# A change to a kernel

A Trainium2 kernel in raw Bass. Each change is traced through the code before it is run; then its result is given, and at the end why.

## The inputs

The reference program's inputs, by name, type and shape:

~~~text
x: float32 [100000, 64]
src: int32 [50000]
dst: int32 [50000]
edge_attr_32: float32 [50000, 32]
edge_type_16: int32 [50000]
L0_gnn_W: float32 [64, 64]
L0_gnn_b: float32 [64]
L1_gnn_We: float32 [32, 64]
L1_gnn_be: float32 [64]
L1_gnn_W1: float32 [64, 64]
L1_gnn_b1: float32 [64]
L1_gnn_W2: float32 [64, 64]
L1_gnn_b2: float32 [64]
L1_gnn_eps_gin: float32 []
L1_gnn_gamma: float32 [64]
L1_gnn_beta: float32 [64]
L2_gnn_W: float32 [64, 64]
L2_gnn_b: float32 [64]
L3_gnn_relation_weight: float32 [16, 64, 64]
L3_gnn_relation_embed: float32 [16, 64]
L3_gnn_W1: float32 [64, 64]
L3_gnn_W2: float32 [64, 64]
~~~

## The kernel

This version passes the check below. Parts that the changes do not touch are left out, as marked.

~~~python
import concourse.bass as bass
from concourse import mybir
from contextlib import ExitStack
P = 128
N, E, D, ED, R = 100000, 50000, 64, 32, 16
NI = 28
NBLK = 28
BLK = P * NI
NPAD = NBLK * BLK
J = 14
NG = 28
GE = P * J
EPAD = NG * GE
EF = EPAD // P
W = NI * D
GW = J * D
TABLE = NG * J
# ... lines 18 to 22 left out
QUARTERS = ((0, 512), (512, 512), (1024, 512), (1536, 256))
# ... lines 24 to 30 left out
SLOTS = 4
PHASES = [("degree", 7), ("stats0", 7), ("norm0", 7), ("edge0", 7), ("node0", 7), ("edge1", 7), ("node1", 7),
          ("edge2", 7), ("node2", 7), ("logits", 14), ("edge3", 7), ("node3", 7)]
AT_PRODUCT, AT_SUM, AT_LOGIT, AT_TURN = 3, 5, 8, 9
def mask_no(turn, r):
    return (turn // 2) * MASKS + (turn % 2) * (R + 1) + r + 1
class Signal:
    def __init__(self, sem, bodies, unit=1):
        self.sem, self.bodies, self.unit, self.base = sem, bodies, unit, {}
        at = 0
        for phase, trips in PHASES:
            self.base[phase] = at
            at += trips * bodies.get(phase, 0)
        self.total = at
    def value(self, phase, k, n):
        return k * (self.bodies[phase] * self.unit) + (self.base[phase] + n) * self.unit
    def end(self, phase):
        trips = dict(PHASES)[phase]
        return (self.base[phase] + trips * self.bodies[phase]) * self.unit
class Steps:
    def __init__(self, engine, sem):
        self.engine, self.sem, self.base, self.n, self.k, self.per = engine, sem, 0, 0, None, 0
    def body(self, k, per):
        self.k, self.per, self.n = k, per, 0
    def body_end(self, trips):
# ... lines 56 to 61 stand in the diff
        if self.k is None:
            self.base, self.n = self.base + 1, 0
            self.engine.wait_ge(self.sem, self.base)
        else:
            self.engine.wait_ge(self.sem, self.k * self.per + (self.base + self.n))
def gnn_kernel(nc, x, src, dst, eattr, etype, W0, b0, We, be, W1, b1, W2, b2, eps_gin, gamma, beta,
               WL2, bL2, RW, REmb, WA, WB, out):
    f32, i32 = mybir.dt.float32, mybir.dt.int32
    ALU, ACT, AX = mybir.AluOpType, mybir.ActivationFunctionType, mybir.AxisListType
    ctx = ExitStack()
    with ctx:
        ctx.enter_context(nc.allow_non_contiguous_dma(reason="64 x 64 weights are transposed while loaded"))
        def sb(name, shape, dt=f32):
            return ctx.enter_context(nc.sbuf_tensor(name, shape, dt))
        def sem(name):
            return ctx.enter_context(nc.semaphore(name))
# ... lines 78 to 101 left out
        X = [sb(f"X{i}", [P, W]) for i in range(SLOTS)]
        A = [sb(f"A{i}", [P, W]) for i in range(SLOTS)]
        H = [sb(f"H{i}", [P, W]) for i in range(SLOTS)]
        C = [sb(f"C{i}", [P, W]) for i in range(2)]
        TT = sb("TT", [P, W])
        HT = sb("HT", [P, W])
        G = [sb(f"G{i}", [P, GW]) for i in range(SLOTS)]
        GB = [sb(f"GB{i}", [P, GW]) for i in range(2)]
        ix = [sb(f"ix{i}", [P, J], i32) for i in range(SLOTS)]
        wx = [sb(f"wx{i}", [P, J], i32) for i in range(SLOTS)]
# ... lines 112 to 118 left out
        nxt_t, prv_t, typ_t = (H[1][:, i * TABLE:(i + 1) * TABLE].bitcast(i32) for i in range(3))
        widx = sb("widx", [P, TABLE], i32)
        dF = sb("dF", [P, TABLE])
        nF = sb("nF", [P, TABLE])
        pF = sb("pF", [P, TABLE])
        tmpT = sb("tmpT", [P, TABLE])
        cont = sb("cont", [P, TABLE])
        hm = sb("hm", [P, TABLE])
        ew = sb("ew", [P, TABLE])
        rden_t = sb("rden_t", [P, TABLE])
        att = sb("att", [P, TABLE])
        contF = sb("contF", [P, EF])
# ... lines 131 to 136 stand in the diff
        typr = H[2][:, 0:4 * P]
        col = sb("col", [P, 4])
        row = sb("row", [1, 4 * P])
        dinv = sb("dinv", [P, NBLK * NI])
        rdeg = sb("rdeg", [P, NBLK * NI])
        st = sb("st", [P, 12, NI])
        def stat(s, n):
            return st[:, 8 + 2 * (s % 2) + n, :]
        ident = sb("ident", [P, P])
        ones = sb("ones", [P, P])
        bd0, bd1, bd2, bdL2, bdA, bdB = (sb(n, [P, P]) for n in ("bd0", "bd1", "bd2", "bdL2", "bdA", "bdB"))
# ... lines 148 to 154 left out
        eps1 = sb("eps1", [P, 1])
# ... lines 156 to 169 left out
        dcolf, oldc, newc, same = (G[3][:, 8 * i:8 * i + w] for i, w in enumerate((1, 1, 1, 4)))
        erow = G[0][:, P:P + ED]
        ranks = H[0][:, 0:TABLE]
        cnts, sums0 = H[1][:, 0:NPAD // P], H[2][:, 0:NPAD // P]
        onesN = H[3][:, 0:NPAD // P]
        TP = [ctx.enter_context(nc.psum_tensor(f"TP{i}", [P, 512], f32)) for i in range(2)]
        MP = [ctx.enter_context(nc.psum_tensor(f"MP{i}", [P, 512], f32)) for i in range(2)]
        OP = [ctx.enter_context(nc.psum_tensor(f"OP{i}", [P, 512], f32)) for i in range(4)]
        TURN_BANKS = {"edge0": MP, "edge1": TP, "edge2": MP, "edge3": MP}
        BR0, BR2, BRL2 = (brows[0:1, P * i:P * (i + 1)] for i in range(3))
        BRE = brows[0:1, 3 * P:]
        MASKED = [C[i // 2][:, (i % 2) * GW:(i % 2 + 1) * GW] for i in range(3)]
        NODE = ("node0", "node1", "node2", "node3")
# ... lines 183 to 186 left out
        LOADS = {"stats0": 1, "norm0": 1, "node0": 3, "node1": 3, "node2": 2, "node3": 3}
        STORES = {"norm0": 1, "node0": 2, "node1": 2, "node2": 2, "node3": 1}
# ... lines 189 to 192 left out
        z_ready = signal("z_ready", {"node0": 4, "node1": 4, "node2": 4, "node3": 8})
        ROUNDS = {"node0": 16, "node1": 16, "node2": 16, "node3": 32}
        tp_full = signal("tp_full", {**ROUNDS, "logits": 8})
        tt_full = signal("tt_full", {**ROUNDS, "logits": 8})
        mp_full = signal("mp_full", {"node1": 16})
        ht_full = signal("ht_full", {"node1": 16})
        op_full = signal("op_full", ROUNDS)
        u_full = signal("u_full", {"node0": 4, "node1": 4, "node2": 4, "node3": 8})
        LN = {"stats0": 4, "node0": 4, "node1": 8, "node2": 4}
# ... lines 202 to 205 left out
        usquared = signal("usquared", {"node0": 4})
        unorm = signal("unorm", {"node0": 4})
        unorm2 = signal("unorm2", {"node0": 4})
        utanh = signal("utanh", {"node0": 4})
# ... lines 210 to 261 left out
        dve_step = sem("dve_step")
# ... lines 263 to 268 left out
        def rotate(engine, parts, steps=None):
# ... lines 270 to 272 left out
            def at(k, s, i):
                for part, lag, _ in parts:
                    if i is None:
# ... lines 276 to 290 left out
        def layer(engine, together, apart, steps=None):
            flag = engine.value_load(even[0:1, 0:1], min_val=0, max_val=1)
            start = steps.base if steps else 0
            with engine.If(flag):
                together()
            end = steps.base if steps else 0
            with engine.Else():
                if steps:
                    steps.base = start
                apart()
            assert not steps or steps.base == end, (steps.base, end)
        block = ctx.enter_context(nc.Block())
        def rows(t):
            return t[:, 0:W].rearrange("p (i d) -> p i d", d=D)
        def half_of(t, half):
            return t[:, half * W // 2:(half + 1) * W // 2]
# ... lines 307 to 312 left out
        FEED = {"stats0": [(X, x)], "norm0": [(X, x)], "node0": [(X, x), (A, agg), (H, h_even)],
                "node1": [(X, xs), (A, agg), (H, h_odd)], "node2": [(X, xs), (A, agg)],
                "node3": [(X, xs), (A, agg), (H, h_odd)]}
        DRAIN = {"norm0": [(H, h_even)], "node0": [(X, xs), (H, h_odd)], "node1": [(X, xs), (H, h_even)],
                 "node2": [(X, xs), (H, h_odd)], "node3": [(X, out)]}
        TAIL_IO = {"stats0": 16, "norm0": 32, "node0": 48, "out": 64}
        SOURCE = {"edge0": h_even, "edge1": h_odd, "edge2": h_even, "logits": h_odd}
        @block.sync
        def _(sp):
            n = [0]
            def weight(to, frm):
                sp.dma_start(to, frm).then_inc(weights_in, 16)
# ... lines 325 to 327 left out
            def copy(to, frm):
                sp.dma_start(to, frm).then_inc(copied, 16)
# ... lines 330 to 340 left out
            copy(deg_d.rearrange("(p a) o -> p (a o)", p=P), A[0][:, 0:NPAD // P])
# ... lines 342 to 345 left out
            def table(to, frm, s):
                sp.dma_start(to, frm).then_inc(s, 16)
# ... lines 348 to 358 left out
            for to, frm in ((bd0, W0), (bd1, W1), (bd2, W2)):
                for a in (0, D):
                    weight(to[a:a + D, a:a + D], frm)
            for to, frm in ((bdL2, WL2), (bdA, WA), (bdB, WB)):
                for a in (0, D):
                    weight(to[a:a + D, a:a + D], frm.rearrange("o i -> i o"))
            for a in range(4):
                weight(bdE[a * ED:(a + 1) * ED, a * D:(a + 1) * D], We)
            for to, frm, times in ((BR0, b0, 2), (BRE, be, 4), (BR2, b2, 2), (BRL2, bL2, 2)):
                for a in range(times):
                    weight(to[0:1, a * D:(a + 1) * D], frm.unsqueeze(0))
# ... lines 370 to 376 left out
            weight(eps1[:, :], eps_gin.broadcast_to([P, 1]))
# ... lines 378 to 401 left out
            def fill(k, s, i):
                sp.dma_start(node_rows(agg, k * 4 + s), A[0][:, :]).then_inc(filled, 16)
            def load_rows(buf, frm, phase, k, s, i):
                if i == NBLK - 1 and frm is x:
                    lo = (NBLK - 1) * BLK
                    sp.dma_start(buf[s][0:TAIL_P, :], x[lo:lo + TAIL_P * NI, :].rearrange("(p i) d -> p (i d)", i=NI)
                                 ).then_inc(loaded[s].sem, 16)
                    sp.dma_start(buf[s][TAIL_P:TAIL_P + 1, 0:TAIL_I * D],
                                 x[lo + TAIL_P * NI:N, :].rearrange("(p i) d -> p (i d)", i=TAIL_I)).then_inc(tail_io, 16)
                else:
                    sp.dma_start(buf[s][:, :], node_rows(frm, k * 4 + s)).then_inc(loaded[s].sem, 16)
            def load_for_stats(k, s, i):
                if i is None or i >= SLOTS:
                    sp.wait_ge(centered.sem, centered.value("stats0", k - 1, 2 * (s + 1)))
                load_rows(X, x, "stats0", k, s, i)
# ... lines 417 to 421 left out
            def load(phase, after=None):
                def part(k, s, i):
                    before = stored[s].value(phase, k, 0)
                    if i is None or i >= SLOTS:
# ... lines 426 to 435 left out
            def store(phase):
                def part(k, s, i):
                    sp.wait_ge(block_done.sem, block_done.value(phase, k, s + 1))
                    for buf, to in DRAIN[phase]:
                        if i == NBLK - 1 and to is out:
                            lo = (NBLK - 1) * BLK
                            sp.dma_start(out[lo:lo + TAIL_P * NI, :].rearrange("(p i) d -> p (i d)", i=NI), buf[s][0:TAIL_P, :]
                                         ).then_inc(stored[s].sem, 16)
                            sp.dma_start(out[lo + TAIL_P * NI:N, :].rearrange("(p i) d -> p (i d)", i=TAIL_I),
                                         buf[s][TAIL_P:TAIL_P + 1, 0:TAIL_I * D]).then_inc(tail_io, 16)
                        else:
                            sp.dma_start(node_rows(to, k * 4 + s), buf[s][:, :]).then_inc(stored[s].sem, 16)
                return part
            def attributes(k, s, i):
                if i is None or i >= 2:
# ... lines 451 to 453 left out
            def fetched(k, s, i):
                if i is None or i >= 2:
# ... lines 456 to 478 left out
            def type_load(h, g):
                by_parity = typ_jp[bass.ds(g * J, J), :].rearrange("(i a) p -> a i p", a=2)
                for a in range(2):
                    sp.dma_start(X[h][a * D:(a + 1) * D, 0:GW].rearrange("q (i p) -> q i p", p=P),
# ... lines 483 to 518 left out
        def _(pool):
            step = Steps(pool, pool_step)
            for t in (bd0, bd1, bd2, bdL2, bdA, bdB, bdE, bdR, bdM):
                step(nc.gpsimd.memset(t[:, :], 0.0))
            for t in (A[0], X[SLOTS - 1]):
# ... lines 524 to 529 left out
            step(nc.gpsimd.memset(ident[:, :], 0.0))
            step(nc.gpsimd.memset(lneps[:, :], LN_EPS))
            step(nc.gpsimd.affine_select(out=ident[:, :], in_=ident[:, :], compare_op=ALU.not_equal, fill=1.0,
                                         base=0, pattern=[[-1, P]], channel_multiplier=1))
            step(nc.gpsimd.memset(relid[:, :], -1.0))
            for a in (0, D):
                step(nc.gpsimd.iota(relid[a:a + R, :], pattern=[[0, 1]], base=0, channel_multiplier=1,
# ... lines 537 to 540 left out
            step(nc.gpsimd.iota(bounds[:, :], pattern=[[BLK, NG]], base=-BLK, channel_multiplier=0,
                                allow_small_or_imprecise_dtypes=True))
            step(nc.gpsimd.memset(ahead, 1.0))
            step(nc.gpsimd.affine_select(out=ahead, in_=ahead, compare_op=ALU.is_gt, fill=0.0, base=0,
                                         pattern=[[-1, P]], channel_multiplier=1))
            pool.sem_inc(consts, 1)
            def scatter(phase, width=D, to=agg):
                def part(k, s, i):
                    hold(pool, rows_ready.sem, rows_ready.value(phase, k, s + 1))
                    for j in range(J):
                        pool.indirect_dma_start(to, bass.IndirectOffsetOnAxis(ap=wx[s][:, j:j + 1], axis=0),
# ... lines 552 to 560 left out
            def gather(phase):
                def part(k, s, i):
                    if i is None or i >= SLOTS:
# ... lines 564 to 567 left out
            step(nc.gpsimd.partition_all_reduce(okr[:, :], ok[:, :], P, bass.bass_isa.ReduceOp.add))
# ... lines 569 to 572 left out
            with pool.If(flag):
                for to, frm in ((ea_d[0:E, :].rearrange("(a b) d -> a (b d)", a=400), eattr.rearrange("(a b) d -> a (b d)", a=400)),
                                (ea_d[E:, :].rearrange("(p a) d -> p (a d)", p=16), A[0][0:16, 0:(EPAD - E) * ED // 16])):
                    pool.dma_start(to, frm).then_inc(attributes_in, 16)
            with pool.Else():
# ... lines 578 to 580 left out
                pool.dma_start(ea_r[E:, :].rearrange("(p a) d -> p (a d)", p=16),
                               A[0][0:16, 0:(EPAD - E) * ED // 16]).then_inc(sort_load, 16)
# ... lines 583 to 606 left out
                with pool.Fori(0, TABLE) as t:
# ... lines 608 to 615 left out
                    for to, index, last, frm in ((dst_d.unsqueeze(1), pidx_front, FRONT + EPAD - 1, dcol),
                                                 (src_d.unsqueeze(1), pidx, EPAD - 1, scol),
                                                 (typ_d.unsqueeze(1), pidx, EPAD - 1, tcol), (ea_d, pidx, EPAD - 1, erow)):
                        pool.indirect_dma_start(to, bass.IndirectOffsetOnAxis(ap=index[:, 0:1], axis=0), frm[:, :], None,
# ... lines 620 to 625 left out
            for edge, before in (("edge0", "norm0"), ("edge1", "node0"), ("edge2", "node1")):
# ... lines 627 to 629 left out
            for s in range(SLOTS):
                pool.wait_ge(stored[s].sem, stored[s].end("node2"))
# ... lines 632 to 645 left out
        def _(pe):
            pe.wait_ge(weights_in, 16 * N_WEIGHTS)
            pe.wait_ge(turn_in, 1)
            nc.tensor.transpose(MP[0][0:NG, 0:P], hmc[:, :], ident[:, :])
            for a in range(4):
                h = min(P, TABLE - a * P)
                ins = nc.tensor.transpose(OP[a][0:h, 0:P], tmpT[:, a * P:a * P + h], ident[:, :])
            ins.then_inc(ready_tab, 1)
            def flat_turns(n):
                pe.wait_ge(turn_in, n)
                nc.tensor.transpose(TP[0][0:1, 0:P], col[:, 0:1], ident[:, :])
                nc.tensor.transpose(TP[0][0:1, P:2 * P], col[:, 1:2], ident[:, :]).then_inc(ready_tab, 1)
                pe.wait_ge(turn_in, n + 1)
# ... lines 659 to 670 stand in the diff
                    for c in range(0, width, P):
                        if brow is not None:
                            nc.tensor.matmul(OP[q][:, c:c + P], ones[0:1, :], brow[0:1, 0:P], start=True, stop=False)
                        ins = nc.tensor.matmul(OP[q][:, c:c + P], TT[:, lo + c:lo + c + P], bd[:, :],
# ... lines 675 to 685 stand in the diff
                    nc.tensor.matmul(MP[q % 2][:, 0:width], bd1[:, :], TT[:, lo:lo + width],
                                     start=True, stop=True).then_inc(mp_full.sem, 1)
                def product(q):
                    pe.wait_ge(ht_full.sem, ht_full.value(phase, k, 4 * r + q + 1))
                    lo, width = QUARTERS[q]
                    for c in range(0, width, P):
                        nc.tensor.matmul(OP[q][:, c:c + P], ones[0:1, :], BR2[0:1, 0:P], start=True, stop=False)
                        ins = nc.tensor.matmul(OP[q][:, c:c + P], HT[:, lo + c:lo + c + P], bd2[:, :],
# ... lines 694 to 700 stand in the diff
                        product(q - 2)
                hidden(3)
                product(2)
                product(3)
            def second_round(k, s, i):
                pe.wait_ge(z_ready.sem, z_ready.value("node3", k, 2 * s + 2))
                one_round("node3", k, 2 * s + 1, C[s % 2], bdB, None)
            def rounds(phase, beside=False):
# ... lines 709 to 715 stand in the diff
                            one_round(phase, k, s, A[s], bd0, BR0)
                        elif phase == "node1":
                            if beside:
# ... lines 719 to 725 stand in the diff
            def carries(phase):
                def part(k, s, i):
                    hold(pe, tails_ready.sem, tails_ready.value(phase, k, s + 1))
                    nc.tensor.transpose(TURN_BANKS[phase][0][0:D, 0:P], G[s][:, (J - 1) * D:J * D], ident[:, :]).then_inc(tails_turned.sem, 1)
                    hold(pe, carry_ready.sem, carry_ready.value(phase, k, s + 1))
                    nc.tensor.transpose(TURN_BANKS[phase][1][:, 0:D], ST[:, 0:P], ident[0:D, 0:D]).then_inc(carry_turned.sem, 1)
                return part
            def attributes(wait_rounds):
                def part(k, s, i):
                    pe.wait_ge(ea_loaded[s % 2].sem, ea_loaded[s % 2].value("edge1", k, s // 2 + 1))
                    if wait_rounds and (i is None or i >= 4):
                        assert LAG == 3
                        pe.wait_ge(u_full.sem, u_full.value("node1", k - 1, s + 1))
                    for a in range(4):
                        w = min(P, J * ED - a * P)
                        ins = nc.tensor.transpose(OP[0][0:w, a * P:(a + 1) * P], EAb[s % 2][:, a * P:a * P + w], ident[:, :])
                    ins.then_inc(ea_turned.sem, 1)
                    pe.wait_ge(et_full.sem, et_full.value("edge1", k, s + 1))
                    for a in range(4):
                        w = min(P, J * ED - a * P)
                        to = MP[a // 2][:, (a % 2) * 256:(a % 2) * 256 + 2 * w]
                        nc.tensor.matmul(to, ones[0:1, :], BRE[0:1, 0:2 * w], start=a % 2 == 0, stop=False)
                        nc.tensor.matmul(to, ET[0:w, a * P:(a + 1) * P], bdE[0:w, 0:2 * w], start=False, stop=False)
                return part
            def add_rows(k, s, i):
                pe.wait_ge(gathered[s].sem, gathered[s].value("edge1", k, J))
                for q, (lo, width) in enumerate(HALVES):
                    ins = nc.tensor.matmul(MP[q][:, 0:width], ident[:, :], G[s][:, lo:lo + width], start=False, stop=True)
                ins.then_inc(ea_done.sem, 1)
# ... lines 755 to 769 left out
            def transposes(k, turn):
                h, side = TURNS[turn]
                s = 2 * h + side
                pe.wait_ge(gathered[s].sem, gathered[s].value("logits", k, J))
                for q, (lo, width) in enumerate(HALVES):
                    for c in range(0, width, P):
                        ins = nc.tensor.transpose(TP[q][:, c:c + P], G[s][:, lo + c:lo + c + P], ident[:, :])
                    ins.then_inc(tp_full.sem, 1)
            def feature_sum(k, h):
                pe.wait_ge(prod_ready.sem, prod_ready.value("logits", k, h + 1))
                for i in range(J // 2):
                    ins = nc.tensor.matmul(MP[0][:, 2 * i:2 * i + 2], HT[:, i * P:(i + 1) * P], halves[:, :],
                                           start=True, stop=True)
                ins.then_inc(att_full.sem, 1)
            def logits_body(k, first, last):
                for turn, (h, side) in enumerate(TURNS):
# ... lines 786 to 789 left out
                    for r in range(R + side):
                        pe.wait_ge(masked.sem, masked.value("logits", k, mask_no(turn, r)))
                        for q, (lo, width) in enumerate(HALVES):
                            weights = bdR[:, r * P:(r + 1) * P] if r < R else bdM[:, :]
                            ins = nc.tensor.matmul(OP[2 * (1 - side) + q][:, 0:width], weights,
                                                   MASKED[(mask_no(turn, r) - 1) % 3][:, lo:lo + width],
                                                   start=r == 0, stop=r == R + side - 1)
                        ins.then_inc(mask_used.sem, 1)
                        if r == AT_SUM and side and not start:
                            feature_sum(*before)
                        if r == AT_TURN and not (last and turn == 3):
                            transposes(k if turn < 3 else k + 1, (turn + 1) % 4)
# ... lines 802 to 811 left out
            nc.tensor.transpose(MP[0][0:NG, 0:P], hmc[:, :], ident[:, :]).then_inc(ready_tab, 1)
            pe_layer(3)
        @block.scalar
        def _(act):
            act.wait_ge(consts, 1)
            act.wait_ge(weights_in, 16 * N_WEIGHTS)
            def squares(phase, k, s, nth):
                for half in range(2):
                    act.wait_ge(centered.sem, centered.value(phase, k, 2 * nth + half - 1))
                    nc.scalar.activation(half_of(H[s], half), half_of(C[s % 2], half), ACT.Square).then_inc(squared.sem, 1)
            def deviation(phase, k, s, nth):
                act.wait_ge(var_ready.sem, var_ready.value(phase, k, nth))
                nc.scalar.activation(stat(s, 1), stat(s, 0), ACT.Sqrt, scale=1.0 / D, bias=lneps[:, 0:1]).then_inc(std_ready.sem, 1)
# ... lines 825 to 840 left out
            def one_round(phase, k, r, to, order):
                base = 4 * r
                def turned(q):
                    lo, width = QUARTERS[q]
                    act.wait_ge(tp_full.sem, tp_full.value(phase, k, base + q + 1))
                    nc.scalar.activation(TT[:, lo:lo + width], TP[q % 2][:, 0:width], ACT.Copy).then_inc(tt_full.sem, 1)
                def hidden(q):
                    lo, width = QUARTERS[q]
                    act.wait_ge(mp_full.sem, mp_full.value(phase, k, base + q + 1))
                    nc.scalar.activation(HT[:, lo:lo + width], MP[q % 2][:, 0:width], ACT.Relu,
                                         bias=b1c[:, 0:1]).then_inc(ht_full.sem, 1)
                def result(q):
                    lo, width = QUARTERS[q]
                    act.wait_ge(op_full.sem, op_full.value(phase, k, base + q + 1))
                    ins = nc.scalar.activation(to[:, lo:lo + width], OP[q][:, 0:width], ACT.Copy)
                    if q == 3:
                        ins.then_inc(u_full.sem, 1)
                        if phase == "node0":
                            act.wait_ge(u_full.sem, u_full.value(phase, k, r + 1))
                for item in order:
                    {"t": turned, "h": hidden, "r": result}[item[0]](int(item[1]))
            MLP_ORDER = ("t0", "t1", "h0", "t2", "h1", "r0", "t3", "h2", "r1", "h3", "r2", "r3")
            ORDER = ("t0", "t1", "r0", "t2", "r1", "t3", "r2", "r3")
            def lengths(k, s, i):
                act.wait_ge(unorm2.sem, unorm2.value("node0", k, s + 1))
                nc.scalar.activation(st[:, 3, :], st[:, 2, :], ACT.Sqrt).then_inc(unorm.sem, 1)
                act.wait_ge(unorm.sem, unorm.value("node0", k, s + 1))
                nc.scalar.activation(st[:, 5, :], st[:, 3, :], ACT.Tanh).then_inc(utanh.sem, 1)
# ... lines 869 to 874 stand in the diff
                        one_round(phase, k, s, A[s], (MLP_ORDER if phase == "node1" else ORDER)[:5])
                return part
            def rest(phase):
                def part(k, s, i):
                    one_round(phase, k, s, A[s], (MLP_ORDER if phase == "node1" else ORDER)[5:])
                    if phase == "node0":
                        nc.scalar.activation(H[s][:, :], A[s][:, :], ACT.Square).then_inc(usquared.sem, 1)
                return part
# ... lines 883 to 907 left out
            def turned(k, turn):
                side = TURNS[turn][1]
                for q, (lo, width) in enumerate(HALVES):
                    act.wait_ge(tp_full.sem, tp_full.value("logits", k, 2 * turn + q + 1))
                    nc.scalar.activation(H[side][:, lo:lo + width], TP[q][:, 0:width], ACT.Copy).then_inc(tt_full.sem, 1)
            def logits_body(k, last):
                for turn, (h, side) in enumerate(TURNS):
                    if not (last and turn == 3):
                        turned(k if turn < 3 else k + 1, (turn + 1) % 4)
                    if side:
                        act.wait_ge(mask_used.sem, mask_used.value("logits", k, mask_no(turn, R)))
                        for q, (lo, width) in enumerate(HALVES):
                            ins = nc.scalar.activation(TT[:, lo:lo + width], OP[q][:, 0:width], ACT.Tanh)
                        ins.then_inc(tanh_done.sem, 1)
# ... lines 922 to 930 left out
            nc.scalar.activation(nF[:, :], nF[:, :], ACT.Exp)
# ... lines 932 to 934 left out
        def _(dve):
# ... lines 936 to 942 left out
            step(v.tensor_reduce(ok[:, :], f1[:, :], AX.X, ALU.min))
# ... lines 944 to 948 left out
            with dve.Else():
                sort = Steps(dve, sort_step)
                with dve.Fori(0, TABLE) as t:
# ... lines 952 to 956 left out
                    sort(v.tensor_reduce(same[:, 0:1], drowf[:, :], AX.X, ALU.add))
                    sort(v.tensor_tensor(drowf[:, :], drowf[:, :], ahead[:, :], ALU.mult))
                    sort(v.tensor_reduce(same[:, 1:2], drowf[:, :], AX.X, ALU.add))
                    sort(v.tensor_tensor(ranks[:, bass.ds(t, 1)], oldc[:, :], same[:, 1:2], ALU.add))
                    sort(v.tensor_tensor(newc[:, :], oldc[:, :], same[:, 0:1], ALU.add))
                    sort(v.tensor_tensor(same[:, 2:3], same[:, 0:1], same[:, 1:2], ALU.subtract))
                    sort(v.tensor_scalar(same[:, 2:3], same[:, 2:3], 1.5, None, ALU.is_ge))
                    sort(v.scalar_tensor_tensor(out=same[:, 3:4], in0=same[:, 2:3], scalar=SKIP, in1=dcolf[:, :],
                                                op0=ALU.mult, op1=ALU.add))
# ... lines 966 to 970 left out
                sort(v.tensor_tensor_scan(sums0[:, :], onesN[:, :], cnts[:, :], 0.0, ALU.mult, ALU.add))
# ... lines 972 to 975 left out
                sort(v.tensor_tensor_scan(row[0:1, P + 1:2 * P], onesN[0:1, 0:P - 1], row[0:1, 0:P - 1], 0.0, ALU.mult, ALU.add))
# ... lines 977 to 979 left out
                sort(v.tensor_scalar(sums0[:, :], sums0[:, :], col[:, 1:2], None, ALU.add))
                dve.sem_inc(sort_summed, 1)
                with dve.Fori(0, TABLE) as t:
                    sort.body(t, 4)
                    dve.wait_ge(sort_old, t * 16 + 16 * (TABLE + 1))
                    sort(v.tensor_tensor(same[:, 0:1], oldc[:, :], ranks[:, bass.ds(t, 1)], ALU.add))
                    sort(v.tensor_copy(pidx[:, :], same[:, 0:1]))
                    sort(v.tensor_scalar(same[:, 1:2], same[:, 0:1], float(FRONT), None, ALU.add))
# ... lines 988 to 994 left out
            def edges(t, g):
                return t[:, bass.ds(g * J, J)]
            step(v.tensor_copy(dF[:, :], dst_t[:, :]))
            step(v.tensor_copy(nF[:, :], nxt_t[:, :]))
# ... lines 999 to 1001 left out
            step(v.tensor_tensor(tmpT[:, :], dF[:, :], nF[:, :], ALU.is_equal))
            step(v.scalar_tensor_tensor(out=pF[:, :], in0=tmpT[:, :], scalar=SKIP, in1=dF[:, :], op0=ALU.mult, op1=ALU.add))
            step(v.tensor_copy(widx[:, :], pF[:, :]))
# ... lines 1005 to 1009 left out
            step(v.tensor_reduce(evenf[0:1, 0:1], evenf[0:1, 2:NG], AX.X, ALU.min))
# ... lines 1011 to 1022 left out
            def flat_scan(out_t, keep, vals, op0, op1, zero, turn_no):
                step(v.tensor_tensor_scan(out_t[:, :], keep[:, :], vals[:, :], zero, op0, op1))
                step(v.tensor_copy(col[:, 0:1], out_t[:, EF - 1:EF]))
                if op0 == ALU.add:
                    step(v.tensor_reduce(col[:, 1:2], keep[:, :], AX.X, ALU.min))
                else:
                    step(v.tensor_tensor_scan(dF[:, 0:EF], keep[:, :], keep[:, :], 1.0, ALU.mult, ALU.bypass))
# ... lines 1030 to 1032 left out
                step(v.tensor_copy(row[0:1, 0:2 * P], TP[0][0:1, 0:2 * P]))
# ... lines 1034 to 1037 left out
                step(v.tensor_copy(col[:, 2:3], TP[1][:, 0:1]))
                step(v.tensor_tensor_scan(out_t[:, :], keep[:, :], vals[:, :], col[:, 2:3], op0, op1))
            step(v.memset(f3[:, :], 1.0))
            flat_scan(f2, contF, f3, ALU.mult, ALU.add, 0.0, 2)
# ... lines 1042 to 1044 left out
                return t[:, bass.ds(b * NI, NI)]
            def center(t, s, total=None):
                total = stat(s, 0) if total is None else total
                step(v.tensor_reduce(total, rows(t), AX.X, ALU.add))
                for half in range(2):
                    lo, hi = half * NI // 2, (half + 1) * NI // 2
                    step(v.scalar_tensor_tensor(out=rows(C[s % 2])[:, lo:hi, :], in0=spread(total[:, lo:hi], NI // 2), scalar=-1.0 / D,
                                                in1=rows(t)[:, lo:hi, :], op0=ALU.mult, op1=ALU.add))
# ... lines 1053 to 1062 stand in the diff
                dve.wait_ge(std_ready.sem, std_ready.value(phase, k, nth))
                step(v.reciprocal(stat(s, 0), stat(s, 1)))
            def relu_scaled(s, scale=None):
                scale = stat(s, 0) if scale is None else scale
                step(v.scalar_tensor_tensor(out=rows(H[s]), in0=rows(C[s % 2]), scalar=0.0, in1=spread(scale, NI),
                                            op0=ALU.max, op1=ALU.mult))
            def block_ready(phase, k, s, i):
                dve.wait_ge(loaded[s].sem, loaded[s].value(phase, k, LOADS[phase]))
                if i == NBLK - 1 and phase in TAIL_IO:
                    dve.wait_ge(tail_io, TAIL_IO[phase])
            def degree(k, s, i):
                if i is None or i >= SLOTS:
                    dve.wait_ge(scattered[s].sem, scattered[s].value("degree", k, 0))
                step(v.tensor_copy(wx[s][:, :], edges(widx, k * 4 + s)))
                step(v.tensor_copy(G[s][:, 0:J], edges(rden_t, k * 4 + s)))
                dve.sem_inc(rows_ready.sem, 1)
            def stats_center(k, s, i):
                block_ready("stats0", k, s, i)
                center(X[s], s, nodes(sums_t, k * 4 + s))
            def stats_variance(k, s, i):
                variance("stats0", k, s, s + 1)
            def stats_rstd(k, s, i):
                dve.wait_ge(std_ready.sem, std_ready.value("stats0", k, s + 1))
                step(v.reciprocal(nodes(rstd_t, k * 4 + s), stat(s, 1)))
            dve.wait_ge(flat_in, 32)
            rotate(dve, [(degree, 0, 2), (stats_variance, 1, VARIANCE_STEPS), (stats_center, 0, CENTER_STEPS),
                         (stats_rstd, 1, 1)], step)
            dve.wait_ge(flat_in, 48)
            step(v.tensor_scalar(dinv[:, :], rdeg[:, :], 1.0, None, ALU.add))
            dve.sem_inc(sqrt_in, 1)
            dve.wait_ge(sqrt_out, 1)
            step(v.reciprocal(dinv[:, :], dinv[:, :]))
            step(v.tensor_scalar_max(rdeg[:, :], rdeg[:, :], 1.0))
# ... lines 1096 to 1101 stand in the diff
                step(v.scalar_tensor_tensor(out=rows(C[s % 2]), in0=spread(nodes(sums_t, k * 4 + s), NI), scalar=-1.0 / D,
                                            in1=rows(X[s]), op0=ALU.mult, op1=ALU.add))
                relu_scaled(s, nodes(rstd_t, k * 4 + s))
                dve.sem_inc(block_done.sem, 1)
            rotate(dve, [(norm0, 0, 2)], step)
            def indices(phase):
                def part(k, s, i):
                    step(v.tensor_copy(ix[s][:, :], edges(src_t, k * 4 + s)))
                    dve.sem_inc(ix_ready.sem, 1)
                return part
            def messages(phase):
                def part(k, s, i):
                    g = k * 4 + s
                    rows3 = G[s][:, :].rearrange("p (j d) -> p j d", d=D)
                    if phase == "edge1":
                        dve.wait_ge(messages_made.sem, messages_made.value(phase, k, s + 1))
                    elif phase != "edge3":
                        dve.wait_ge(gathered[s].sem, gathered[s].value(phase, k, J))
                    else:
                        if i is None or i >= SLOTS:
                            dve.wait_ge(scattered[s].sem, scattered[s].value(phase, k, 0))
                        dve.wait_ge(ea_loaded[s % 2].sem, ea_loaded[s % 2].value(phase, k, s // 2 + 1))
# ... lines 1124 to 1130 stand in the diff
                def part(k, s, i):
                    for j in range(1, J):
                        step(v.scalar_tensor_tensor(out=G[s][:, j * D:(j + 1) * D], in0=G[s][:, (j - 1) * D:j * D],
                                                    scalar=cont[:, bass.ds((k * 4 + s) * J + j, 1)], in1=G[s][:, j * D:(j + 1) * D],
                                                    op0=ALU.mult, op1=ALU.add))
                    dve.sem_inc(tails_ready.sem, 1)
                    step(v.tensor_copy(ST[:, 0:1], ST[:, P:P + 1]))
                return part
            CHAIN_STEPS = J
            def carry(phase):
                def part(k, s, i):
# ... lines 1142 to 1144 left out
                    step(v.tensor_tensor_scan(ST[:, 1:P + 1], hmT[:, bass.ds(g * P, P)], TURN_BANKS[phase][0][0:D, 0:P],
                                              ST[:, 0:1], ALU.mult, ALU.add))
# ... lines 1147 to 1149 left out
                    step(v.tensor_tensor(carried, TURN_BANKS[phase][1][:, 0:D].unsqueeze(1).broadcast_to([P, J, D]),
                                         spread(edges(hm, g), J), ALU.mult))
                    step(v.tensor_tensor(rows3, rows3, carried, ALU.add))
                    if phase == "edge3":
                        step(v.tensor_tensor(rows3, rows3, spread(edges(rden_t, g), J), ALU.mult))
                    dve.sem_inc(rows_ready.sem, 1)
                return part
            CARRY_STEPS = {"edge0": 3, "edge1": 3, "edge2": 3, "edge3": 4}
            def project_in(phase):
                def part(k, s, i):
                    b = k * 4 + s
                    block_ready(phase, k, s, i)
                    if phase == "node0":
# ... lines 1163 to 1181 stand in the diff
                        step(v.tensor_tensor(rows(A[s]), rows(A[s]), spread(st[:, 7, :], NI), ALU.mult))
                        step(v.tensor_tensor(X[s][:, :], X[s][:, :], A[s][:, :], ALU.add))
                        center(X[s], s)
                    elif phase == "node1":
                        dve.wait_ge(u_full.sem, u_full.value(phase, k, s + 1))
                        leaky(A[s], 0.2)
                        center(A[s], s)
                    elif phase == "node2":
                        dve.wait_ge(u_full.sem, u_full.value(phase, k, s + 1))
                        step(v.tensor_tensor(X[s][:, :], X[s][:, :], A[s][:, :], ALU.add))
# ... lines 1192 to 1198 stand in the diff
                        dve.sem_inc(block_done.sem, 1)
                return part
            TAKE_STEPS = {"node0": 2 + CENTER_STEPS, "node1": 1 + CENTER_STEPS, "node2": 1 + CENTER_STEPS, "node3": 4}
            def variances(phase, norms):
                return lambda k, s, i: variance(phase, k, s, norms * s + 1)
            def give_out(phase):
                def part(k, s, i):
                    if phase == "node1":
                        rstd(phase, k, s, 2 * s + 1)
                        step(v.tensor_tensor(rows(A[s]), rows(C[s % 2]), spread(stat(s, 0), NI), ALU.mult))
                        step(v.tensor_tensor(rows(A[s]), rows(A[s]), gam[:, :].unsqueeze(1).broadcast_to([P, NI, D]), ALU.mult))
                        step(v.tensor_tensor(rows(A[s]), rows(A[s]), bet[:, :].unsqueeze(1).broadcast_to([P, NI, D]), ALU.add))
                        step(v.tensor_tensor(X[s][:, :], X[s][:, :], A[s][:, :], ALU.add))
                        center(X[s], s)
# ... lines 1213 to 1219 left out
            GIVE_STEPS = {"node0": 2, "node1": 7 + CENTER_STEPS + VARIANCE_STEPS, "node2": 2}
            def lengths(k, s, i):
                dve.wait_ge(usquared.sem, usquared.value("node0", k, s + 1))
                step(v.tensor_reduce(st[:, 2, :], rows(H[s]), AX.X, ALU.add))
                step(v.tensor_scalar_max(st[:, 2, :], st[:, 2, :], MIN_NORM * MIN_NORM))
                dve.sem_inc(unorm2.sem, 1)
            def factors(k, s, i):
                dve.wait_ge(utanh.sem, utanh.value("node0", k, s + 1))
                step(v.reciprocal(st[:, 6, :], st[:, 3, :]))
                step(v.scalar_tensor_tensor(out=st[:, 7, :], in0=st[:, 5, :], scalar=MAX_NORM, in1=st[:, 6, :],
                                            op0=ALU.min, op1=ALU.mult))
            def dve_layer(n):
# ... lines 1232 to 1237 left out
                def project_part(lag):
                    return [(project_in(node), lag, PROJECT_STEPS[node])] + ([(factors, lag + 1, 2)] if n == 0 else [])
# ... lines 1240 to 1256 left out
            def pair_indices(h, g):
                step(v.tensor_copy(ix[2 * h + 1][:, :], edges(dst_t, g)))
                step(v.tensor_copy(ix[2 * h][:, :], edges(src_t, g)))
# ... lines 1260 to 1262 left out
            def product(k, h):
                dve.wait_ge(mask_used.sem, mask_used.value("logits", k, (h + 1) * MASKS))
                dve.wait_ge(tanh_done.sem, tanh_done.value("logits", k, h + 1))
                for q, (lo, width) in enumerate(HALVES):
                    step(v.tensor_tensor(HT[:, lo:lo + width], OP[2 + q][:, 0:width], TT[:, lo:lo + width], ALU.mult))
                dve.sem_inc(prod_ready.sem, 1)
            def logit(k, h):
                dve.wait_ge(att_full.sem, att_full.value("logits", k, h + 1))
                step(v.tensor_copy(edges(att, k * 2 + h), MP[0][:, 0:J]))
            def logits_body(k, first, last):
                for turn, (h, side) in enumerate(TURNS):
# ... lines 1274 to 1277 left out
                    dve.wait_ge(tt_full.sem, tt_full.value("logits", k, 2 * turn + 2))
                    for r in range(R + side):
                        nth = mask_no(turn, r)
                        if nth > 3 or not first:
                            dve.wait_ge(mask_used.sem, mask_used.value("logits", k, nth - 3))
                        to = MASKED[(nth - 1) % 3]
                        if r < R:
                            step(v.scalar_tensor_tensor(out=to, in0=X[h][:, 0:GW], scalar=float(r),
                                                        in1=H[side][:, 0:GW], op0=ALU.is_equal, op1=ALU.mult))
                        else:
                            step(v.tensor_scalar(to, X[h][:, 0:GW], relid[:, 0:1], None, ALU.is_equal))
# ... lines 1289 to 1307 left out
            step(v.tensor_scalar(nF[:, 0:EF], contF[:, :], NEG, -NEG, ALU.mult, ALU.add))
            flat_scan(f2, nF, f1, ALU.add, ALU.max, -NEG, 4)
# ... lines 1310 to 1316 left out
            step(v.tensor_tensor(contF[:, :], contF[:, :], f3[:, :], ALU.mult))
            step(v.tensor_tensor(ew[:, :], att[:, :], dF[:, :], ALU.subtract))
            step(v.tensor_tensor(nF[:, :], pF[:, :], dF[:, :], ALU.subtract))
            step(v.tensor_scalar_min(nF[:, :], nF[:, :], 0.0))
# ... lines 1321 to 1324 left out
            step(v.tensor_tensor(cont[:, :], cont[:, :], nF[:, :], ALU.mult))
            step(v.tensor_tensor(hm[:, :], hm[:, :], tmpT[:, :], ALU.mult))
            step(v.tensor_copy(hmc[:, :], view3(hm)[:, :, J - 1]))
            flat_scan(f2, contF, f1, ALU.mult, ALU.add, 0.0, 6)
# ... lines 1329 to 1358 left out
~~~

## The check

Each version is built for the chip and then run in the instruction-level simulator with its race detector on. The run must end, and the outputs must be finite and agree with the reference within bounds. A version can fail by a data race, a semaphore race, a deadlock, NaN or inf, wrong values, a read of memory that it has not written, or a refusal by the build. The simulator fills memory that was never written with NaN and refuses most reads of bytes that still belong to an earlier tile.

## Change 1, to the kernel above

~~~diff
--- before.py
+++ after.py
@@ -56,6 +56,11 @@
         assert self.n == self.per, ("instructions in a body", self.n, "said", self.per)
         self.base += trips * self.per
         self.k, self.n = None, 0
+    def also(self, instruction):
+        instruction.then_inc(self.sem, 1)
+        self.n += 1
+        if self.k is None:
+            self.base, self.n = self.base + 1, 0
     def __call__(self, instruction):
         instruction.then_inc(self.sem, 1)
         self.n += 1
@@ -131,6 +136,7 @@
         f1 = sb("f1", [P, EF])
         f2 = sb("f2", [P, EF])
         f3 = sb("f3", [P, EF])
+        ident_eps = nF[:, 0:P]
         hmT = sb("hmT", [D, NG * P])
         hmc = sb("hmc", [P, NG])
         hmr = sb("hmr", [NG, P])
@@ -659,12 +665,17 @@
                 nc.tensor.transpose(TP[1][:, 0:1], row[0:1, 2 * P:3 * P], ident[0:1, 0:1]).then_inc(ready_tab, 1)
             flat_turns(2)
             pe.wait_ge(even_in, 1)
-            def turn(src_tile, q):
+            def turn(src_tile, q, plus=None, scale=None):
                 lo, width = QUARTERS[q]
                 for c in range(0, width, P):
-                    ins = nc.tensor.transpose(TP[q % 2][:, c:c + P], src_tile[:, lo + c:lo + c + P], ident[:, :])
+                    to, cols = TP[q % 2][:, c:c + P], slice(lo + c, lo + c + P)
+                    if plus is None:
+                        ins = nc.tensor.transpose(to, src_tile[:, cols], ident[:, :])
+                    else:
+                        nc.tensor.matmul(to, src_tile[:, cols], ident[:, :], start=True, stop=False)
+                        ins = nc.tensor.matmul(to, plus[:, cols], scale, start=False, stop=True)
                 ins.then_inc(tp_full.sem, 1)
-            def one_round(phase, k, r, src_tile, bd, brow):
+            def one_round(phase, k, r, src_tile, bd, brow, plus=None):
                 def product(q):
                     pe.wait_ge(tt_full.sem, tt_full.value(phase, k, 4 * r + q + 1))
                     lo, width = QUARTERS[q]
@@ -675,11 +686,11 @@
                                                start=brow is None, stop=True)
                     ins.then_inc(op_full.sem, 1)
                 for q in range(4):
-                    turn(src_tile, q)
+                    turn(src_tile, q, plus, ident[:, :])
                     if q:
                         product(q - 1)
                 product(3)
-            def mlp_round(phase, k, r, src_tile):
+            def mlp_round(phase, k, r, src_tile, plus):
                 def hidden(q):
                     pe.wait_ge(tt_full.sem, tt_full.value(phase, k, 4 * r + q + 1))
                     lo, width = QUARTERS[q]
@@ -694,7 +705,7 @@
                                                start=False, stop=True)
                     ins.then_inc(op_full.sem, 1)
                 for q in range(4):
-                    turn(src_tile, q)
+                    turn(src_tile, q, plus, ident_eps)
                     if q:
                         hidden(q - 1)
                     if q > 1:
@@ -709,7 +720,7 @@
                 def part(k, s, i):
                     if phase == "node3":
                         pe.wait_ge(z_ready.sem, z_ready.value(phase, k, 2 * s + 1))
-                        one_round(phase, k, 2 * s, A[s], bdA, None)
+                        one_round(phase, k, 2 * s, A[s], bdA, None, H[s])
                     else:
                         pe.wait_ge(z_ready.sem, z_ready.value(phase, k, s + 1))
                         if phase == "node0":
@@ -719,7 +730,7 @@
                                 group = (k, s + LAG) if s + LAG < 4 else (k + 1, s + LAG - 4)
                                 if i is None or i + LAG < NG:
                                     pe.wait_ge(messages_made.sem, messages_made.value("edge1", group[0], group[1] + 1))
-                            mlp_round(phase, k, s, A[s])
+                            mlp_round(phase, k, s, A[s], H[s])
                         else:
                             one_round(phase, k, s, A[s], bdL2, BRL2)
                 return part
@@ -869,6 +880,7 @@
             def rounds(phase):
                 def part(k, s, i):
                     if phase == "node3":
+                        act.wait_ge(z_ready.sem, z_ready.value(phase, k, 2 * s + 2))
                         one_round(phase, k, 2 * s, A[s], ORDER)
                         one_round(phase, k, 2 * s + 1, H[s], ORDER)
                     else:
@@ -1053,10 +1065,10 @@
                     dve.sem_inc(centered.sem, 1)
             CENTER_STEPS = 3
             def variance(phase, k, s, nth):
-                for half in range(2):
+                for half, issue in enumerate((step.also, step)):
                     lo, hi = half * NI // 2, (half + 1) * NI // 2
                     dve.wait_ge(squared.sem, squared.value(phase, k, 2 * nth + half - 1))
-                    step(v.tensor_reduce(stat(s, 0)[:, lo:hi], rows(H[s])[:, lo:hi, :], AX.X, ALU.add))
+                    issue(v.tensor_reduce(stat(s, 0)[:, lo:hi], rows(H[s])[:, lo:hi, :], AX.X, ALU.add))
                 dve.sem_inc(var_ready.sem, 1)
             VARIANCE_STEPS = 2
             def rstd(phase, k, s, nth):
@@ -1096,6 +1108,7 @@
             step(v.reciprocal(rdeg[:, :], rdeg[:, :]))
             dve.wait_ge(weights_in, 16 * N_WEIGHTS)
             step(v.tensor_scalar_add(eps1[:, :], eps1[:, :], 1.0))
+            step(v.tensor_scalar(ident_eps, ident[:, :], eps1[:, 0:1], None, ALU.mult))
             step(v.tensor_tensor(rstd_t[:, :], rstd_t[:, :], dinv[:, :], ALU.mult))
             def norm0(k, s, i):
                 block_ready("norm0", k, s, i)
@@ -1124,7 +1137,7 @@
                         step(v.tensor_tensor(rows3, GB[s % 2][:, :].rearrange("p (j d) -> p j d", d=D),
                                              spread(edges(ew, g), J), ALU.mult))
                         dve.sem_inc(gb_used.sem, 1)
-                    step(v.tensor_copy(wx[s][:, :], edges(widx, g)))
+                    step.also(v.tensor_copy(wx[s][:, :], edges(widx, g)))
                 return part
             MESSAGE_STEPS = {"edge0": 1, "edge1": 1, "edge2": 1, "edge3": 2}
             def chain(phase):
@@ -1163,19 +1176,17 @@
                         step(v.tensor_tensor(A[s][:, :], A[s][:, :], H[s][:, :], ALU.add))
                         step(v.tensor_tensor(rows(A[s]), rows(A[s]), spread(nodes(dinv, b), NI), ALU.mult))
                     elif phase == "node1":
-                        step(v.scalar_tensor_tensor(out=A[s][:, :], in0=H[s][:, :], scalar=eps1[:, 0:1], in1=A[s][:, :],
-                                                    op0=ALU.mult, op1=ALU.add))
+                        pass
                     elif phase == "node2":
                         step(v.tensor_tensor(rows(A[s]), rows(A[s]), spread(nodes(rdeg, b), NI), ALU.mult))
                     else:
+                        dve.sem_inc(z_ready.sem, 1)
                         step(v.tensor_tensor(C[s % 2][:, :], A[s][:, :], H[s][:, :], ALU.mult))
-                        step(v.tensor_tensor(A[s][:, :], A[s][:, :], H[s][:, :], ALU.add))
-                        dve.sem_inc(z_ready.sem, 1)
                     dve.sem_inc(z_ready.sem, 1)
                 return part
-            PROJECT_STEPS = {"node0": 2, "node1": 1, "node2": 1, "node3": 2}
-            def leaky(t, slope):
-                step(v.scalar_tensor_tensor(out=t[:, :], in0=t[:, :], scalar=slope, in1=t[:, :], op0=ALU.mult, op1=ALU.max))
+            PROJECT_STEPS = {"node0": 2, "node1": 0, "node2": 1, "node3": 1}
+            def leaky(t, slope, issue=step):
+                issue(v.scalar_tensor_tensor(out=t[:, :], in0=t[:, :], scalar=slope, in1=t[:, :], op0=ALU.mult, op1=ALU.max))
             def take_in(phase):
                 def part(k, s, i):
                     if phase == "node0":
@@ -1192,7 +1203,7 @@
                         center(X[s], s)
                     else:
                         dve.wait_ge(u_full.sem, u_full.value(phase, k, 2 * s + 2))
-                        leaky(A[s], 0.01)
+                        leaky(A[s], 0.01, step.also)
                         leaky(H[s], 0.01)
                         step(v.tensor_tensor(A[s][:, :], A[s][:, :], H[s][:, :], ALU.add))
                         step(v.tensor_tensor(X[s][:, :], X[s][:, :], A[s][:, :], ALU.add))
~~~

### Trace

1. The diff, hunk by hunk.
 - `Steps.also`: increments the step semaphore and the count, with no wait.
 - `ident_eps = nF[:, 0:P]`: an alias of 128 of nF's 392 columns.
 - PE `turn`: with `plus`, two fp32 matmuls into TP[q % 2] replace a transpose. `one_round` and `mlp_round` take `plus`; node3 round 2s and node1 pass H[s].
 - ACT node3: a new wait on z_ready at 2s + 2.
 - DVE `variance`: its first half goes through `also`.
 - DVE writes ident_eps after eps1.
 - `messages`: the wx copy goes through `also`.
 - `project_in`: node1 is empty. node3 increments z_ready, multiplies, increments again. PROJECT_STEPS changes.
 - node3 `take_in`: `leaky(A[s], ...)` uses `also`.

2. `also` counting. Outside a loop `also` raises base by 1; the next `__call__` raises it again and waits for that base, so its wait needs both completions. In a body, `also` raises n by 1 and the next call, which raises it again, waits for `k * per + base + n`. If `also` closes trip k, the first call of trip k + 1 waits for `(k + 1) * per + base + 1`, which includes it. All increments come from one in-order engine, and the value waited for is the total issued so far, so no other increment can satisfy it early. The body assert still sees the same n.

3. What may overlap an unwaited instruction?
 - `variance`: half 0 writes columns 0:14 of stat and half 1 writes 14:28, reading disjoint rows of H[s]. `var_ready` follows the waited second half.
 - `leaky(A[s])` and `leaky(H[s])` touch different buffers, and the sum A + H comes after the wait of the second. TAKE_STEPS stays at 4.
 - The wx copy reads widx and writes wx[s]. The chain's 13 steps on G[s] and the carry's steps come before `rows_ready`, and the pool holds on that before using wx[s]. The first of those steps already waits for the copy, so the scatter cannot read stale indices.
 - The Trainium skill's Vector page warns of a hang where two SBUF inputs start in different quadrants. All these tiles start at partition 0.

4. Arithmetic of `turn`. The skill's TensorE page gives a matmul as lhsT.T @ rhs. The first matmul gives A^T, the second adds H^T times `ident_eps`, so TP holds (A + eps1·H)^T, the old node1 input. For node3 `scale` is `ident`, giving (A + H)^T, the removed DVE sum. Calls with `plus` None (node0, node2, second round) still transpose. Operands are 128 x 128 fp32 SBUF; outputs are 128 columns of a 512-column bank.

5. Accumulation in one bank. Quarter 0 has c = 0, 128, 256, 384, each a start=True then a start=False pair. Does the start at c = 128 break the columns at c = 0? The PSUM page says that `first_mm` clears bits over the bank, not data. The pair at c = 0 was already finished, and nothing accumulates there again. Quarter 3 has two pairs. The groups are sequential, never open together.

6. Bank reuse. turn(0) writes TP[0], turn(1) TP[1], then product(0) or hidden(0) waits tt_full for q = 0 before turn(2) rewrites TP[0]. Likewise q = 1 precedes turn(3). The last products wait for quarters 2 and 3 before the next round. In node1 the carry of edge1 also reads TP from DVE, but those are waited steps, and the node1 z_ready increment follows in DVE program order, so removing the node1 step does not move the turn ahead of a pending read.

7. Identity matmul against transpose: a NaN in one row would spread over the chunk's columns. Are the padded node rows finite? For block 27, s = 3, the load fills only the tail. X[3] is among the pool's memset tiles, and later stale contents are results of full blocks, hence finite. The h stores write whole blocks; `fill` writes agg from A[0], also a memset tile. Zero times finite adds zero.

8. Who writes ident_eps first? nF receives nxt_t, feeds tmpT, and both printed uses precede the new `tensor_scalar`. That instruction reads ident and eps1 after a waited step on eps1. ident comes from the pool. PE already transposes with ident after waiting only on weights and on DVE's `turn_in`; the bd weight loads waited for here overwrite pool-memset tiles. The exact waits for consts are in left-out lines. PE's first read of ident_eps comes after node1's z_ready, which DVE increments much later. The printed next writes of nF come after logits, after node1's u_full. Left-out lines between could touch nF; none printed does.

9. node1 readiness. With the body `pass`, `block_ready` still waits for `loaded[s]` at 3 loads, then z_ready rises: four per body, as declared. PE therefore reads A[s] and H[s] after the DMAs land. Who overwrites H[s]? ACT squares, after centering, which follows u_full; that follows op_full, after all turns. A[s] columns 0:512 are overwritten at r0, after op_full of quarter 0, hence after turn(0) read them. Later turns read other columns.

10. node3. For s = 0: z_ready 1, product A·H into C[0], z_ready 2; for s = 3 the values are 7 and 8. PE may start round 2s during the product; both only read A and H. Could ACT's r0 overwrite A[s] while DVE still multiplies? The added wait at 2s + 2 holds ACT until the waited product is done, and the same wait covers H[s], written in round 2s + 1. PE's second round waits for that value too. The product does not depend on ACT's round 2s, since formerly it came before even the first increment, so no cycle appears. H[s] is read by PE only in round 2s, ahead of round 2s + 1's op_full.

11. Step totals. node1 issues 0 steps and says 0; node3 issues 1 and says 1; edges still say 1 or 2, with `also` counted. A part of zero steps only contributes zero to the body's sum.

12. Weighing. No fault stands. The riskiest new access is ACT's write of A[s] in node3 beside the DVE product, closed by `act.wait_ge(z_ready.sem, z_ready.value(phase, k, 2 * s + 2))`. The residue is an unseen use of nF between setup and node1. The forecast is a pass.

Verdict before the run: it passes the check (chance of passing: 88 in 100).

### Result

The version passed the check.

## Why change 1 passed

A near version failed with a data race:

~~~text
RaceCondition: Single-core race (core 0)
WRITE(A0) without proper synchronization with prior op READ(A0) which is DVE instruction #4257, but this WRITE is only synchronized with DVE instructions through #4256.
Prior Instruction I-32520 : DVE TensorTensor out=[dt.float32@C0_set:[[1792, 128], [1, 1792]]] in=[dt.float32@A0_set:[[1792, 128], [1, 1792]], dt.float32@H0_set:[[1792, 128], [1, 1792]]] op=AluOpType.mult  update:S[dve_step]++1
Current Instruction I-18606 : ACT Activation wait:S[op_full]>=337 out=[dt.float32@A0_set:[[1792, 128], [1, 512]]] in=[dt.float32@OP0_set:[[512, 128], [1, 512]], 0, 1, 0] func=ActivationFunctionType.Copy 
~~~

From that version to this one:

~~~diff
--- before.py
+++ after.py
@@ -881,4 +881,5 @@
                 def part(k, s, i):
                     if phase == "node3":
+                        act.wait_ge(z_ready.sem, z_ready.value(phase, k, 2 * s + 2))
                         one_round(phase, k, 2 * s, A[s], ORDER)
                         one_round(phase, k, 2 * s + 1, H[s], ORDER)
~~~

The version could most easily have broken in node3. PE now forms A + H itself, so DVE increments `z_ready` once before `step(v.tensor_tensor(C[s % 2][:, :], A[s][:, :], H[s][:, :], ALU.mult))`. PE can finish quarter 0, and ACT's copy of `OP[0]` into A[s] is due, while DVE may still read A[s].

ACT's `op_full` wait proves only PE's progress, and PE's first round waits only for 2s + 1, an increment issued before the product. The line that keeps it right is `act.wait_ge(z_ready.sem, z_ready.value(phase, k, 2 * s + 2))`: the second increment follows the product, whose `step` waits for its completion.

The near version lacks exactly that line. Its message names the pair: the DVE multiply reading A0 and H0 into C0, and the ACT Copy writing A0[0:512] with only `wait:S[op_full]>=337`. ACT is "only synchronized with DVE instructions through #4256", and the product is #4257.

The deciding rule is in the message: a write must be ordered after an earlier engine's read. The Trainium skill's overview says the same of the chip: engines run in parallel and order only through semaphores. There the overwritten columns could spoil the product; that is likely, not run on hardware.

The trace in hindsight. The forecast was right, and step 10 decided it: it asked whether ACT's first result could overwrite A[s] during the product and closed that with the added wait, the near version's only missing line.

Step 8's "both printed uses precede" holds for the two setup uses it names: nF is also printed later, in the `NEG` scaling, the `flat_scan` that follows it, the subtraction, the minimum, the Exp and the cont product. These come after the logits, as the same step then says.

Steps 7 and 8 rested on left-out lines: the padded rows' initial values, the exact consts waits, and further uses of nF. The simulator pass settles those doubts for this check, finite outputs included; it settles nothing about the chip.

To carry over. When a change signals a consumer engine before another engine's read of the same buffer is done, check that the engine which later overwrites that buffer waits for that read too, itself or through a consumer that waited for it, and not only for a consumer that did not.
